# A change to a kernel

A Trainium2 kernel in raw Bass. Each change is traced through the code before it is run; then its result is given, and at the end why.

## The inputs

From the reference program:

~~~python
kernel_name = 'mk_gnn_preln_d2_gnn_r32_c0e4cc'
~~~

The reference program's inputs, by name, type and shape:

~~~text
x: float32 [3125, 256]
src: int32 [53125]
dst: int32 [53125]
edge_type_16: int32 [53125]
L0_gnn_U: float32 [4, 256, 16]
L0_gnn_Dmat: float32 [256, 256]
L0_gnn_head_w: float32 [4]
L1_gnn_relvectors: float32 [16, 256]
L1_gnn_w_ih: float32 [768, 256]
L1_gnn_w_hh: float32 [768, 256]
L1_gnn_b_ih: float32 [768]
L1_gnn_b_hh: float32 [768]
~~~

## The kernel

This version passes the check below. Parts that the changes do not touch are left out, as marked.

~~~python
import concourse.bass as bass
from concourse import mybir
from contextlib import ExitStack
FRONT = 192
PAD_NODE = 1 << 20
WINDOW = 125
TILES = 18
BIG = 1.0e30
HALO_EDGES = 128
def gnn_kernel(nc, x, edges, U, Dmat, head_w, rel, w_ih, w_hh, b_ih, b_hh, out):
    fp32, int32, bf16 = mybir.dt.float32, mybir.dt.int32, mybir.dt.bfloat16
    ALU, ACT = mybir.AluOpType, mybir.ActivationFunctionType
    AXX = mybir.AxisListType.X
    N, D = x.shape
    K, _, R = U.shape
    KR = K * R
    RELS = rel.shape[0]
    G3 = w_ih.shape[0]
    W, C = WINDOW, TILES
    NW = N // W
    SPAN = C * 128
    EP = edges.shape[1]
    E = EP - FRONT - SPAN - 256
    EF = E // W
    CH = D // 128
# ... lines 26 to 28 left out
    PAIRS = NW // 2
    EPS, THRESH = 1e-5, 0.5 * 0.1
    assert N == NW * W and NW % 2 == 1 and BLOCKS <= NW and E == EF * W and C == CHUNKS[-1][1]
    ctx = ExitStack()
    with ctx:
        def sb(name, shape, dt=fp32):
            return ctx.enter_context(nc.sbuf_tensor(name, shape, dt))
        def sem(name):
            return ctx.enter_context(nc.semaphore(name))
        zu_table = nc.dram_tensor("zu_table", [N, KR], fp32, kind="Internal").ap()
        h2_table = nc.dram_tensor("h2_table", [N, D], fp32, kind="Internal").ap()
        logit_table = nc.dram_tensor("logit_table", [K, BLOCKS * SPAN], fp32, kind="Internal").ap()
# ... lines 41 to 48 stand in the diff
        kind_col = sb("kind_col", [128, NW, C])
        ident = sb("ident", [128, 128])
        iota_w = sb("iota_w", [128, 128])
        iota_p = sb("iota_p", [128, 1])
        win_first = sb("win_first", [128, NW])
# ... lines 54 to 65 stand in the diff
            v = SH[0:p, at:at + n]
            return v if dt == fp32 else v.bitcast(dt)
        rows_i = part(3 * C, 0, NW * 128, int32)
        rows_f = part(3 * C, NW * 128, NW * 128)
        at = 2 * NW * 128
        dcur = part(W, at, EF, int32)
# ... lines 72 to 83 left out
        setup = sb("setup", [128, 3536])
        def carve(region, p, sizes):
            at, views = 0, []
            for q, size in zip(p, sizes):
                n = size if isinstance(size, int) else size[0] * size[1]
                v = region[0:q, at:at + n]
# ... lines 90 to 97 stand in the diff
        rest = sb("rest", [W, 2, KR])
# ... lines 99 to 105 stand in the diff
        tdiff = sb("tdiff", [1, NW])
        bad = sb("bad", [1, 3])
        general = sb("general", [1, 1], int32)
        hw = sb("hw", [KR, K])
# ... lines 110 to 116 stand in the diff
        relT = sb("relT", [128, CH * RELS])
        brow = sb("brow", [1, 2, G3])
        bfull = sb("bfull", [1, 4 * D])
        halo_i = sb("halo_i", [K * C, 2, HALO], int32)
        cutf = sb("cutf", [K * C, 2, HALO])
        oh = sb("oh", [128, 2, C * W])
# ... lines 123 to 129 stand in the diff
        ohk = sb("ohk", [128, C * RELS])
# ... lines 131 to 138 left out
        aggT = sb("aggT", [KR, W])
# ... lines 140 to 142 left out
        tmp = sb("tmp", [W, D])
        h2s = sb("h2s", [W, 2, D])
        banks = [ctx.enter_context(nc.psum_tensor(f"bank{i}", [128, 512], fp32)) for i in range(8)]
        def ps(i, p, a, b):
            return banks[i][0:p, a:b]
        l_dst = sem("l_dst")
        l_x = [sem(f"l_x{i}") for i in range(5)]
        l_small = sem("l_small")
        l_rows = sem("l_rows")
        l_gru = sem("l_gru")
        l_bc = [sem(f"l_bc{h}") for h in range(2)]
        l_halo = [sem(f"l_halo{h}") for h in range(2)]
        l_h2 = [sem(f"l_h2{h}") for h in range(2)]
# ... lines 156 to 168 left out
        c_ident = sem("c_ident")
        v_half = sem("v_half")
        a_cnt = sem("a_cnt")
        c_const = sem("c_const")
        c_first = sem("c_first")
        v_chk = sem("v_chk")
# ... lines 175 to 178 left out
        p_tot = sem("p_tot")
        starts_ready = sem("starts_ready")
# ... lines 181 to 186 stand in the diff
        a_head = sem("a_head")
        v_bst = sem("v_bst")
        v_mv = sem("v_mv")
        a_rstd = sem("a_rstd")
        v_nmr = sem("v_nmr")
        a_hn = sem("a_hn")
        p_hT = sem("p_hT")
# ... lines 194 to 200 stand in the diff
        oht_made = sem("oht_made")
# ... lines 202 to 224 left out
        grad_made = sem("grad_made")
        x1_made = sem("x1_made")
# ... lines 227 to 267 left out
        any_red_kept = sem("any_red_kept")
# ... lines 269 to 275 stand in the diff
        block = ctx.enter_context(nc.Block())
        def flat(t3, t, n):
            f = t3.rearrange("p a b -> p (a b)") if len(t3.shape) == 3 else t3
            return f[:, bass.ds(t * n, n)]
        def windows(eng, body):
            with eng.Fori(0, PAIRS) as i:
# ... lines 282 to 287 stand in the diff
                step(2 * i + 1, i, 1, False, False)
                step(2 * i + 2, i + 1, 0, False, False)
            step(NW - 2, PAIRS - 1, 1, False, False)
            step(NW - 1, PAIRS, 0, False, True)
        def way(eng, windowed, by_blocks):
            eng.wait_ge(flag_ready, 1)
# ... lines 294 to 297 left out
            with eng.Else():
                by_blocks()
        @block.sync
        def _(sp):
            for off, to, loaded in ((0, dcur, l_dst), (1, dnext, l_next), (HALO_EDGES + 1, dfar, l_next)):
                sp.dma_start(to, edges[1, FRONT + off:FRONT + off + E].rearrange("(p f) -> p f", p=W)).then_inc(loaded, 16)
# ... lines 304 to 315 stand in the diff
                sp.dma_start(dst_bc[h], bass.AP(edges.tensor, one.offset, [[0, W], [1, SPAN]])).then_inc(l_bc[h], 16)
                hal = edges[1, bass.ds(first + FRONT - 129, (C - 1) * 128 + HALO)]
                sp.dma_start(halo_i[:, h, :], bass.AP(edges.tensor, hal.offset,
                                                      [[128, C], [0, K], [1, HALO]])).then_inc(l_halo[h], 16)
            for i in range(5):
# ... lines 321 to 331 stand in the diff
                sp.wait_ge(st_h2, 16 * (t + 1))
                sp.sem_inc(h2s_free, 1)
# ... lines 334 to 371 left out
            def by_blocks():
# ... lines 373 to 380 left out
                with sp.Fori(0, BLOCKS) as q:
# ... lines 382 to 384 left out
                    for k in range(K):
                        if k:
                            sp.wait_ge(any_row_used, q * K + k + FREE)
                        one = logit_table[k, bass.ds(q * SPAN, SPAN)]
                        sp.dma_start(any_row, bass.AP(logit_table.tensor, one.offset, [[0, W], [1, SPAN]])).then_inc(l_any_row, 16)
                sp.wait_ge(any_most_made, BLOCKS * K * NW + FREE)
                sp.dma_start(most_table.rearrange("(t p) k -> p t k", p=W), any_most[:, :, :]).then_inc(any_most_out, 16)
                with sp.Fori(0, PAIRS) as i:
                    store_h2(2 * i, 0)
# ... lines 394 to 399 stand in the diff
        def _(pool):
            nc.gpsimd.iota(win_first[:, :], pattern=[[W, NW]], base=0, channel_multiplier=0,
                           allow_small_or_imprecise_dtypes=True).then_inc(c_first, 1)
            nc.gpsimd.memset(ident[:, :], 0.0).then_inc(c_pool, 1)
            nc.gpsimd.iota(iota_w[:, :], pattern=[[1, 128]], base=0, channel_multiplier=0,
                           allow_small_or_imprecise_dtypes=True).then_inc(c_const, 1)
            nc.gpsimd.iota(iota_p[:, :], pattern=[[0, 1]], base=0, channel_multiplier=1,
                           allow_small_or_imprecise_dtypes=True).then_inc(c_const, 1)
            nc.gpsimd.iota(node_id[:, :], pattern=[[W, NW]], base=0, channel_multiplier=1,
# ... lines 409 to 415 stand in the diff
            nc.gpsimd.affine_select(out=head_rows[:, :], in_=head_rows[:, :], compare_op=ALU.is_ge, fill=0.0,
                                    base=R * KR, pattern=[[1, KR]], channel_multiplier=-R).then_inc(c_pool, 1)
            pool.wait_ge(c_pool, 3)
            nc.gpsimd.affine_select(out=head_rows[:, :], in_=head_rows[:, :], compare_op=ALU.is_ge, fill=0.0,
                                    base=-R * KR + R - 1, pattern=[[-1, KR]], channel_multiplier=R).then_inc(c_const, 1)
            nc.gpsimd.memset(relw[:, :], 0.0).then_inc(c_const, 1)
            nc.gpsimd.memset(L[:, :, :], -BIG).then_inc(c_const, 1)
            pool.wait_ge(c_pool, 1)
            nc.gpsimd.affine_select(out=ident[:, :], in_=ident[:, :], compare_op=ALU.not_equal, fill=1.0,
                                    base=0, pattern=[[-1, 128]], channel_multiplier=1).then_inc(c_ident, 1)
            def gather(t, i, h, table, to, width, done, layer):
# ... lines 427 to 433 left out
                pool.nop(nofuse=True)
                for c, (a, b) in enumerate(CHUNKS):
                    for j in range(a, b):
                        nc.gpsimd.indirect_dma_start(
                            out=to(h, j), out_offset=None, in_=table,
# ... lines 439 to 445 stand in the diff
                windows(pool, lambda t, i, h: gather(
                    t, i, h, h2_table, lambda h, j: hg[h][:, j, :], D, g_h, 1))
            def block_gather(q, n, index, table, to):
                nc.gpsimd.tensor_copy(sidx[:, n % 2, :], index[:, bass.ds(q * C, C)]).then_inc(any_idx, 1)
                def rows():
# ... lines 451 to 456 left out
            def by_blocks():
# ... lines 458 to 480 left out
                with pool.Fori(0, BLOCKS) as q:
                    pool.wait_ge(any_red_made, q * NW + FREE)
                    pool.nop(nofuse=True)
                    a = block_gather(q, 0, sources, h2_table, lambda j: hg[0][:, j, :])
# ... lines 485 to 495 stand in the diff
            for t in range(SPLIT):
                if t:
                    dve.wait_ge(v_cnt, t)
                nc.vector.tensor_scalar(junk[:, 0:EF], dcur, float(W * t), 0.0, ALU.is_lt, ALU.add,
                                        accum_out=cnt[:, t:t + 1]).then_inc(v_cnt, 1)
# ... lines 501 to 531 stand in the diff
            nc.vector.reduce_max(bad[:, 1:2], tdiff[:, :], axis=AXX).then_inc(v_chk, 1)
            dve.wait_ge(v_chk, 6)
# ... lines 534 to 549 stand in the diff
            nc.vector.reciprocal(hst[:, 4:5], hst[:, 3:4]).then_inc(v_head, 1)
            dve.wait_ge(v_head, 4)
            nc.vector.tensor_tensor(hst[:, 5:6], hst[:, 4:5], hst[:, 2:3], ALU.mult).then_inc(v_head, 1)
# ... lines 553 to 578 stand in the diff
                o = oh[:, h, :].rearrange("p (j w) -> p j w", j=C)
                nc.vector.scalar_tensor_tensor(o, in0, win_first[:, bass.ds(t, 1)], col, ALU.add,
                                               ALU.is_equal).then_inc((oh_made, oh2_made)[layer], 1)
            def target_one_hots(t, i, h):
                dve.wait_ge(l_bc[h], 16 * (i + 1))
                nc.vector.tensor_scalar(ohT, dst_bc[h], node_id[0:W, bass.ds(t, 1)], None, ALU.is_equal).then_inc(oht_made, 1)
# ... lines 585 to 652 left out
            def weigh(t, sums):
                nc.vector.tensor_scalar(den[KR:KR + K, 0, :], sums, 1e-16, None, ALU.add).then_inc(den_made, 1)
# ... lines 655 to 657 left out
                dve.wait_ge(agg_kept, t + 1)
# ... lines 659 to 668 stand in the diff
                dve.wait_ge(stat_made, t + 1)
                dve.nop(nofuse=True)
                nc.vector.bn_aggr(mvw[:, :], stat[:, :]).then_inc(var_made, 1)
            def shift(t):
                dve.wait_ge(ln_made, 2 * t + 2)
                nc.vector.scalar_tensor_tensor(rsw[:, 2:3], mvw[:, 0:1], -1.0, rsw[:, 1:2], ALU.mult, ALU.mult).then_inc(rsw_made, 1)
# ... lines 675 to 713 left out
            def by_blocks():
# ... lines 715 to 786 left out
                def finish(t, i, h):
                    weigh(t, any_agg[KR:KR + K, bass.ds(t * W, W)])
                    renew(t)
                    shift(t)
# ... lines 791 to 794 left out
                with dve.Fori(0, BLOCKS) as q:
                    dve.nop(nofuse=True)
                    with dve.Fori(0, NW) as t:
# ... lines 798 to 803 left out
                        dve.nop(nofuse=True)
                        for c in range(CH):
                            a = any_red[:, bass.ds(t * W + c * N, W)]
# ... lines 807 to 825 stand in the diff
                nc.scalar.activation(junk2, dcur, ACT.Sign, bias=half_below[:, t:t + 1], scale=-1.0,
# ... lines 827 to 838 stand in the diff
            act.wait_ge(a_rstd, 2)
            act.wait_ge(v_nmr, 1)
            def normalise(t, h):
                act.wait_ge(p_hT, t + 1)
# ... lines 843 to 868 stand in the diff
                to = (wihT, whhT)[n]
                nc.scalar.activation(to[:, c, half * G3 // 2:(half + 1) * G3 // 2], ps(6 + g % 2, 128, 0, G3 // 2),
                                     ACT.Copy).then_inc(a_wT, 1)
            act.wait_ge(p_relT, 1)
            nc.scalar.activation(relT[:, :], ps(5, 128, 0, CH * RELS), ACT.Copy).then_inc(a_relT, 1)
            act.wait_ge(p_relw, 1)
            nc.scalar.activation(relw[0:RELS, 0:2 * D], ps(6, RELS, 0, 2 * D), ACT.Copy).then_inc(a_relw, 1)
            nc.scalar.activation(relw[0:RELS, 2 * D:3 * D], ps(7, RELS, 0, D), ACT.Copy).then_inc(a_relw, 1)
            act.sem_inc(h2s_free, CREDIT)
            def cuts(t, h):
                act.wait_ge(cut_raw, t + 1)
                nc.scalar.activation(cutf[:, h, 1:HALO], cut[:, h, 1:HALO], ACT.Copy, scale=-BIG).then_inc(cut_made, 1)
# ... lines 881 to 886 stand in the diff
# ... lines 887 to 889 left out
# ... lines 890 to 895 stand in the diff
                nc.scalar.activation(aggraw[:, :], sums, ACT.Copy).then_inc(agg_kept, 1)
            def normalise_rows(t, h):
                act.wait_ge(var_made, t + 1)
                nc.scalar.activation(rsw[:, 0:1], mvw[:, 1:2], ACT.Ln, bias=eps_col[0:W, :]).then_inc(ln_made, 1)
                act.wait_ge(ln_made, 2 * t + 1)
                nc.scalar.activation(rsw[:, 1:2], rsw[:, 0:1], ACT.Exp, scale=-0.5).then_inc(ln_made, 1)
# ... lines 902 to 904 left out
                nc.scalar.activation(h2s[:, h, :], flat(xs[:, :, :], t, D), ACT.Relu, bias=rsw[:, 2:3],
                                     scale=rsw[:, 1:2]).then_inc(h2_made, 1)
            def gru(t, i, h):
                update(t, h, [ps(c, 128, 0, W) for c in range(CH)])
            def update(t, h, sums):
# ... lines 910 to 914 left out
                for c in range(CH):
                    nc.scalar.activation(redT[:, c * W:(c + 1) * W], sums[c], ACT.Copy).then_inc(red_kept, 1)
# ... lines 917 to 920 left out
# ... lines 921 to 926 stand in the diff
                windows(act, gru)
            def by_blocks():
                with act.Fori(0, BLOCKS) as q:
                    act.wait_ge(any_dif, 2 * q + 2)
                    nc.scalar.activation(V[:, :, KR:KR + K].rearrange("p j k -> p k j"),
# ... lines 932 to 968 stand in the diff
                    last = tr(ps(h, 128, c * W, (c + 1) * W), hn[:, h, c * 128:(c + 1) * 128], ident[0:W, 0:W])
                last.then_inc(p_hT, 1)
            def project(t, h, ahead=True):
# ... lines 972 to 980 stand in the diff
            with pe.Fori(0, PAIRS) as i:
# ... lines 982 to 993 stand in the diff
# ... lines 994 to 996 left out
                for m in range(WC // 2):
                    last = tr(ps(6 + g % 2, 128, m * 128, (m + 1) * 128),
                              wrow[:, n * WC + half * WC // 2 + m, c * 128:(c + 1) * 128], ident[:, :])
# ... lines 1000 to 1011 left out
            def target_rows(t):
                pe.wait_ge(oht_made, t + 1)
                pe.wait_ge(zu3_made, 5 * t + 5)
                for c, (a, b) in enumerate(CHUNKS):
                    for j in range(a, b):
                        for m in range(3):
                            last = mm(ps(c, 128, (j - a) * KR, (j - a + 1) * KR), ohT[:, j * 128:(j + 1) * 128],
                                      zu3[:, m, :], start=m == 0, stop=m == 2)
                    last.then_inc(zd_made[c], 1)
            def relation_counts(h, a, b):
                for j in range(a, b):
                    last = mm(ps(7, RELS, 0, W), ohk[:, j * RELS:(j + 1) * RELS], oh[:, h, j * W:(j + 1) * W],
# ... lines 1024 to 1029 stand in the diff
                last.then_inc(LT_made, 1)
# ... lines 1031 to 1035 left out
                tr(ps(4, 128, 0, K * C), segmax[:, :], ident[0:K * C, 0:K * C]).then_inc(mT_made, 1)
# ... lines 1037 to 1053 stand in the diff
                pe.wait_ge(oh2_made, t + 1)
                for q, (a, b) in enumerate(CHUNKS):
# ... lines 1056 to 1093 left out
            def by_blocks():
                for counted in (any_agg_made, any_red_made):
                    pe.sem_inc(counted, FREE)
                with pe.Fori(0, BLOCKS) as q:
                    pe.wait_ge(any_V, q + 1)
                    pe.wait_ge(any_ohk, q + 1)
                    pe.nop(nofuse=True)
                    with pe.Fori(0, NW) as t:
                        n = q * NW + t
                        pe.wait_ge(any_oh, n + 1)
                        pe.wait_ge(any_agg_kept, 2 * n + FREE)
# ... lines 1105 to 1111 stand in the diff
                    with pe.Fori(0, NW) as t:
# ... lines 1113 to 1133 left out
    rows = []
    for name, before, after in (("src", 0, 0), ("dst", -1, PAD_NODE), ("edge_type_16", 0, 0)):
# ... lines 1136 to 1146 left out
~~~

## The check

Each version is built for the chip and then run in the instruction-level simulator with its race detector on. The run must end, and the outputs must be finite and agree with the reference within bounds. A version can fail by a data race, a semaphore race, a deadlock, NaN or inf, wrong values, a read of memory that it has not written, or a refusal by the build. The simulator fills memory that was never written with NaN and refuses most reads of bytes that still belong to an earlier tile.

## Change 1, to the kernel above

~~~diff
--- before.py
+++ after.py
@@ -41,8 +41,7 @@
         most_table = nc.dram_tensor("most_table", [N, K], fp32, kind="Internal").ap()
         xs = sb("xs", [W, NW, D])
         zus = sb("zus", [W, NW, KR])
-        base_all = sb("base", [128, NW * D])
-        base = base_all[0:W, :].rearrange("p (t d) -> p t d", t=NW)
+        wide = sb("wide", [128, NW * D])
         cnt_rows = sb("cnt_rows", [RELS + 1, N])
         src_col = sb("src_col", [128, NW, C], int32)
         dst_col = sb("dst_col", [128, NW, C])
@@ -54,12 +53,12 @@
         node_id = sb("node_id", [128, NW])
         ones = sb("ones", [128, 1])
         eps_col = sb("eps_col", [128, 1])
-        minus_thresh = sb("minus_thresh", [128, 1])
         starts = sb("starts", [1, NW + 2], int32)
         wihT = sb("wihT", [128, CH, G3])
         whhT = sb("whhT", [128, CH, G3])
         relw = sb("relw", [RELS + 1, 4 * D])
         UV = sb("UV", [KR, D])
+        VV = sb("VV", [128, CH, D])
         shared = sb("shared", [128, 2 * C * D])
         SH = shared[:, :]
         def part(p, at, n, dt=fp32):
@@ -90,8 +89,8 @@
                 views.append(v if isinstance(size, int) else v.rearrange("p (a b) -> p a b", a=size[0]))
                 at += n
             return views
-        Ds, DD, UVV, hn, hTs, junk, junk2 = carve(setup, (128, 128, 128, W, 128, W, W),
-                                                  ((CH, D), (CH, D), (CH, KR + D), (2, D), (2, CH * W), EF, EF))
+        Ds, DD, Us, hn, hTs, junk, junk2 = carve(setup, (128, 128, 128, W, 128, W, W),
+                                                  ((CH, D), (CH, D), (CH, KR), (2, D), (2, CH * W), EF, EF))
         wrow, = carve(setup, (128,), ((2 * G3 // 128, D),))
         layer = sb("layer", [128, 3152])
         zu3 = sb("zu3", [W, 3, KR], bf16)
@@ -99,7 +98,8 @@
         prod, V, cut = carve(layer, (128, 128, K * C), (C * KR, (C, KR + K), (2, HALO)))
         cntT, h2T, redT, rz, nn, dd, outs = carve(layer, (RELS + 1, 128, 128, W, W, W, W),
                                                   ((2, W), CH * W, CH * W, (2, 2 * D), D, D, (2, D)))
-        cnt = sb("cnt", [W, NW + 1])
+        cnt = sb("cnt", [W, NW])
+        misfits = sb("misfits", [W, 1])
         unfit = sb("unfit", [W, 2, EF])
         half_below = sb("half_below", [W, NW])
         tot = sb("tot", [1, NW + 2])
@@ -110,7 +110,7 @@
         hwcol = sb("hwcol", [KR, 1])
         hst = sb("hst", [KR, 8])
         mv = sb("mv", [W, NW, 2])
-        bst = sb("bst", [W, 2, 6])
+        bst = sb("bst", [W, NW, 6])
         rstd = sb("rstd", [W, NW])
         nmr = sb("nmr", [W, NW])
         rels = sb("rels", [RELS, D])
@@ -123,7 +123,9 @@
         any_L = oh[:, 1, 0:BLOCKS * K * C]
         any_near_i = oh[:, 1, BLOCKS * K * C:BLOCKS * (K + 1) * C].bitcast(int32)
         any_agg = setup[0:KR + K, 0:N]
-        any_red = base_all[:, 0:CH * N]
+        any_red = wide[:, 0:CH * N]
+        hrow = wide[0:W, 0:D]
+        hTw = wide[:, D:D + CH * W]
         any_most = sb("any_most", [W, NW, K])
         any_top = sb("any_top", [W, 1])
         most_e = sb("most_e", [128, C * K])
@@ -181,6 +183,7 @@
         v_rowf = sem("v_rowf")
         p_col = sem("p_col")
         a_col = sem("a_col")
+        a_rowf = sem("a_rowf")
         p_gd = sem("p_gd")
         v_gd = sem("v_gd")
         v_head = sem("v_head")
@@ -194,7 +197,14 @@
         v_hT = sem("v_hT")
         p_zub = sem("p_zub")
         v_zu = sem("v_zu")
-        a_base = sem("a_base")
+        zu_free = sem("zu_free")
+        p_flag = sem("p_flag")
+        l_rows2 = sem("l_rows2")
+        a_misfit = sem("a_misfit")
+        l_dense = sem("l_dense")
+        hrow_made = sem("hrow_made")
+        hrow_turned = sem("hrow_turned")
+        hTw_kept = sem("hTw_kept")
         p_wT = sem("p_wT")
         a_wT = sem("a_wT")
         v_bias = sem("v_bias")
@@ -269,7 +279,7 @@
         COUNTS = (4, 12, C)
         CREDIT = 2
         FREE = 1
-        SPLIT = 11
+        SPLIT = 6
         GRP = 512 // (3 * C)
         GROUPS = [(a, min(a + GRP, NW)) for a in range(0, NW, GRP)]
         WC = G3 // 128
@@ -282,6 +292,12 @@
                 body(2 * i, i, 0)
                 body(2 * i + 1, i, 1)
             body(NW - 1, PAIRS, 0)
+        def load_rows(eng, a, b, loaded):
+            with eng.Fori(a, b) as t:
+                first = eng.value_load(starts[0:1, bass.ds(t, 1)], min_val=0, max_val=E)
+                rows = edges[0, bass.ds(first + FRONT, SPAN)]
+                eng.dma_start(rows_i[:, bass.ds(t * 128, 128)],
+                              bass.AP(edges.tensor, rows.offset, [[EP, 3], [128, C], [1, 128]])).then_inc(loaded, 16)
         def overlapped(eng, step):
             step(0, 0, 0, True, False)
             with eng.Fori(0, PAIRS - 1) as i:
@@ -304,12 +320,12 @@
             for i in range(5):
                 a, b = i * NW // 5, (i + 1) * NW // 5
                 sp.dma_start(xs[:, a:b, :], x[a * W:b * W, :].rearrange("(t p) d -> p t d", p=W)).then_inc(l_x[i], 16)
+            sp.dma_start(Ds[:, :, :], Dmat.rearrange("(c p) d -> p c d", p=128)).then_inc(l_dense, 16)
+            hrow_w = head_w.rearrange("(a k) -> a k", a=1)
+            sp.dma_start(hw[:, :], bass.AP(hrow_w.tensor, 0, [[0, KR], [1, K]])).then_inc(l_dense, 16)
+            sp.dma_start(hwcol[:, :], bass.AP(hrow_w.tensor, 0, [[1, K], [0, R], [1, 1]])).then_inc(l_dense, 16)
             sp.wait_ge(starts_ready, 1)
-            with sp.Fori(0, NW) as t:
-                first = sp.value_load(starts[0:1, bass.ds(t, 1)], min_val=0, max_val=E)
-                rows = edges[0, bass.ds(first + FRONT, SPAN)]
-                sp.dma_start(rows_i[:, bass.ds(t * 128, 128)],
-                             bass.AP(edges.tensor, rows.offset, [[EP, 3], [128, C], [1, 128]])).then_inc(l_rows, 16)
+            load_rows(sp, *GROUPS[0], l_rows)
             def load_window(t, h):
                 first = sp.value_load(starts[0:1, bass.ds(t, 1)], min_val=0, max_val=E)
                 one = edges[1, bass.ds(first + FRONT, SPAN)]
@@ -321,11 +337,12 @@
                 a, b = i * NW // 5, (i + 1) * NW // 5
                 sp.wait_ge(v_zu, b)
                 sp.dma_start(zu_table[a * W:b * W, :].rearrange("(t p) d -> p t d", p=W), zus[:, a:b, :]).then_inc(st_zu, 16)
-            sp.wait_ge(a_base, NW + CREDIT)
-            for n, w in enumerate((w_ih, w_hh)):
-                sp.dma_start(wrow[:, n * WC:(n + 1) * WC, :], w.rearrange("(c p) d -> p c d", p=128)).then_inc(l_gru, 16)
-                sp.dma_start(brow[:, n, :], (b_ih, b_hh)[n].rearrange("(a d) -> a d", a=1)).then_inc(l_gru, 16)
-            sp.dma_start(rels[:, :], rel).then_inc(l_gru, 16)
+            def load_gru():
+                sp.wait_ge(v_head, 6)
+                for n, w in enumerate((w_ih, w_hh)):
+                    sp.dma_start(wrow[:, n * WC:(n + 1) * WC, :], w.rearrange("(c p) d -> p c d", p=128)).then_inc(l_gru, 16)
+                    sp.dma_start(brow[:, n, :], (b_ih, b_hh)[n].rearrange("(a d) -> a d", a=1)).then_inc(l_gru, 16)
+                sp.dma_start(rels[:, :], rel).then_inc(l_gru, 16)
             def store_h2(t, h):
                 sp.wait_ge(h2_made, t + 1)
                 sp.dma_start(h2_table[bass.ds(t * W, W), :], h2s[:, h, :]).then_inc(st_h2, 16)
@@ -394,6 +411,8 @@
                     store_h2(2 * i + 1, 1)
                 store_h2(NW - 1, 0)
                 second_layer()
+            load_rows(sp, *GROUPS[2], l_rows)
+            load_gru()
             sp.wait_ge(a_col, 9)
             way(sp, windowed, by_blocks)
         @block.gpsimd
@@ -409,7 +428,6 @@
                            allow_small_or_imprecise_dtypes=True).then_inc(c_const, 1)
             nc.gpsimd.memset(ones[:, :], 1.0).then_inc(c_const, 1)
             nc.gpsimd.memset(eps_col[:, :], EPS).then_inc(c_const, 1)
-            nc.gpsimd.memset(minus_thresh[:, :], -THRESH).then_inc(c_const, 1)
             nc.gpsimd.memset(cnt_rows[:, :], 1.0).then_inc(c_const, 1)
             nc.gpsimd.memset(head_rows[:, :], 1.0).then_inc(c_pool, 1)
             pool.wait_ge(c_pool, 2)
@@ -439,7 +457,7 @@
                             in_offset=bass.IndirectOffsetOnAxis(ap=sidx[:, h, j:j + 1], axis=0),
                         ).then_inc(done[h][c], 16)
             def windowed():
-                pool.wait_ge(a_col, len(GROUPS))
+                pool.wait_ge(a_col, 1)
                 windows(pool, lambda t, i, h: gather(
                     t, i, h, zu_table, lambda h, j: zs[h][:, j * KR:(j + 1) * KR], KR, g_zs, 0))
                 pool.wait_ge(st_h2, 16 * NW)
@@ -485,11 +503,14 @@
                     pool.wait_ge(any_idx, 4 * BLOCKS + q + 1)
                     pool.nop(nofuse=True)
                     a()
+            pool.wait_ge(starts_ready, 1)
+            load_rows(pool, *GROUPS[1], l_rows2)
             pool.wait_ge(st_zu, 16 * 5)
             way(pool, windowed, by_blocks)
         @block.vector
         def _(dve):
             dve.sem_inc(V_made, CREDIT)
+            dve.sem_inc(zu_free, CREDIT)
             dve.wait_ge(c_first, 1)
             nc.vector.tensor_scalar(half_below[:, :], win_first[0:W, :], -0.5, None, ALU.add).then_inc(v_half, 1)
             dve.wait_ge(l_dst, 16)
@@ -501,31 +522,41 @@
             dve.wait_ge(l_next, 32)
             nc.vector.tensor_tensor(unfit[:, 0, :], dcur, dnext, ALU.is_gt).then_inc(v_unfit, 1)
             nc.vector.tensor_tensor(unfit[:, 1, :], dcur, dfar, ALU.is_equal).then_inc(v_unfit, 1)
-            dve.wait_ge(p_gd, 1)
-            nc.vector.tensor_copy(DD[:, :, :].rearrange("p c d -> p (c d)"), ps(4, 128, 0, CH * D)).then_inc(v_gd, 1)
-            dve.wait_ge(l_small, 16 * (3 + CH))
-            for c in range(CH):
-                dve.wait_ge(p_gd, 2 + c)
-                nc.vector.tensor_tensor(UVV[:, c, KR:KR + D], Ds[:, c, :], ps(5 + c, 128, 0, D), ALU.subtract).then_inc(v_gd, 1)
-            dve.wait_ge(v_gd, 3)
-            nc.vector.tensor_scalar(UVV[:, :, KR:KR + D], UVV[:, :, KR:KR + D], 0.25, None, ALU.mult).then_inc(v_gd, 1)
-            dve.wait_ge(v_gd, 4)
-            dve.wait_ge(c_ident, 1)
-            for c in range(CH):
-                d = UVV[:, c, KR + c * 128:KR + (c + 1) * 128]
-                nc.vector.scalar_tensor_tensor(d, ident[:, :], 0.5, d, ALU.mult, ALU.add).then_inc(v_gd, 1)
-            dve.wait_ge(l_small, 16 * (3 + CH))
-            nc.vector.reduce_max(hst[:, 0:1], hw[:, :], axis=AXX).then_inc(v_head, 1)
-            dve.wait_ge(v_head, 1)
-            nc.vector.tensor_scalar(hst[:, 1:2], hst[:, 0:1], -1.0, None, ALU.mult).then_inc(v_head, 1)
+            for i in range(5):
+                a, b = i * NW // 5, (i + 1) * NW // 5
+                dve.wait_ge(l_x[i], 16)
+                for t in range(a, b):
+                    nc.vector.bn_stats(bst[:, t, :], xs[:, t, :]).then_inc(v_bst, 1)
+                for t in range(a, b):
+                    dve.wait_ge(v_bst, t + 1)
+                    nc.vector.bn_aggr(mv[:, t, :], bst[:, t, :]).then_inc(v_mv, 1)
             dve.wait_ge(p_tot, 1)
             nc.vector.tensor_copy(tot[:, 0:NW], ps(7, 1, 0, NW)).then_inc(v_chk, 1)
-            nc.vector.tensor_copy(bad[:, 0:1], ps(7, 1, NW, NW + 1)).then_inc(v_chk, 1)
             dve.wait_ge(v_chk, 1)
             nc.vector.tensor_scalar(tot[:, SPLIT:NW], tot[:, SPLIT:NW], float(E), 0.5, ALU.add, ALU.mult).then_inc(v_chk, 1)
-            dve.wait_ge(v_chk, 3)
+            dve.wait_ge(v_chk, 2)
             nc.vector.tensor_copy(starts[:, 0:NW], tot[:, 0:NW]).then_inc(starts_ready, 1)
+            dve.wait_ge(a_rstd, 2)
+            nc.vector.scalar_tensor_tensor(nmr[:, :], mv[:, :, 0], -1.0, rstd[:, :], ALU.mult, ALU.mult).then_inc(v_nmr, 1)
+            def turn_h(t, h):
+                dve.wait_ge(p_hT, t + 1 + CREDIT)
+                nc.vector.tensor_copy(hTs[:, h, :], ps(h, 128, 0, CH * W)).then_inc(v_hT, 1)
+            def project(t, h, ahead=True):
+                if ahead:
+                    turn_h(t + 1, 1 - h)
+                dve.wait_ge(p_zub, t + 1)
+                dve.nop(nofuse=True)
+                nc.vector.tensor_copy(flat(zus[:, :, :], t, KR), ps(2 + h, W, 0, KR)).then_inc(v_zu, 1)
+                dve.wait_ge(v_zu, t + 1)
+                dve.sem_inc(zu_free, 1)
+            turn_h(0, 0)
+            with dve.Fori(0, PAIRS) as i:
+                project(2 * i, 0)
+                project(2 * i + 1, 1)
+            project(NW - 1, 0, False)
             nc.vector.memset(tot[:, NW:NW + 1], float(E)).then_inc(v_chk, 1)
+            dve.wait_ge(p_flag, 1)
+            nc.vector.tensor_copy(bad[:, 0:1], ps(4, 1, 0, 1)).then_inc(v_chk, 1)
             dve.wait_ge(v_chk, 4)
             nc.vector.tensor_tensor(tdiff[:, :], tot[:, 1:NW + 1], tot[:, 0:NW], ALU.subtract).then_inc(v_chk, 1)
             dve.wait_ge(v_chk, 5)
@@ -534,16 +565,26 @@
             nc.vector.scalar_tensor_tensor(bad[:, 2:3], bad[:, 1:2], float(SPAN), bad[:, 0:1], ALU.is_gt, ALU.add).then_inc(v_chk, 1)
             dve.wait_ge(v_chk, 7)
             nc.vector.tensor_scalar(general[:, :], bad[:, 2:3], 0.5, None, ALU.is_gt).then_inc(flag_ready, 1)
-            for i in range(5):
-                dve.wait_ge(l_x[i], 16)
-                for t in range(i * NW // 5, (i + 1) * NW // 5):
-                    if t >= 2:
-                        dve.wait_ge(v_mv, t - 1)
-                    nc.vector.bn_stats(bst[:, t % 2, :], xs[:, t, :]).then_inc(v_bst, 1)
-                    dve.wait_ge(v_bst, t + 1)
-                    nc.vector.bn_aggr(mv[:, t, :], bst[:, t % 2, :]).then_inc(v_mv, 1)
-            dve.wait_ge(a_rstd, 2)
-            nc.vector.scalar_tensor_tensor(nmr[:, :], mv[:, :, 0], -1.0, rstd[:, :], ALU.mult, ALU.mult).then_inc(v_nmr, 1)
+            dve.wait_ge(l_dense, 48)
+            nc.vector.reduce_max(hst[:, 0:1], hw[:, :], axis=AXX).then_inc(v_head, 1)
+            dve.wait_ge(v_head, 1)
+            nc.vector.tensor_scalar(hst[:, 1:2], hst[:, 0:1], -1.0, None, ALU.mult).then_inc(v_head, 1)
+            dve.wait_ge(p_gd, 1)
+            nc.vector.tensor_copy(DD[:, :, :].rearrange("p c d -> p (c d)"), ps(4, 128, 0, CH * D)).then_inc(v_gd, 1)
+            for c in range(CH):
+                dve.wait_ge(p_gd, 2 + c)
+                nc.vector.tensor_tensor(VV[:, c, :], Ds[:, c, :], ps(2 + c, 128, 0, D), ALU.subtract).then_inc(v_gd, 1)
+            dve.wait_ge(v_gd, 3)
+            nc.vector.tensor_scalar(VV[:, :, :], VV[:, :, :], 0.25, None, ALU.mult).then_inc(v_gd, 1)
+            dve.wait_ge(v_gd, 4)
+            dve.wait_ge(c_ident, 1)
+            for c in range(CH):
+                d = VV[:, c, c * 128:(c + 1) * 128]
+                nc.vector.scalar_tensor_tensor(d, ident[:, :], 0.5, d, ALU.mult, ALU.add).then_inc(v_gd, 1)
+            for g in (1, 2):
+                a, b = GROUPS[g]
+                dve.wait_ge((l_rows, l_rows2, l_rows)[g], 16 * (GROUPS[0][1] + b - a if g == 2 else b - a))
+                nc.vector.tensor_copy(rows_f[:, a * 128:b * 128], rows_i[:, a * 128:b * 128]).then_inc(v_rowf, 1)
             dve.wait_ge(a_head, 2)
             nc.vector.reduce_sum(hst[:, 3:4], hw[:, :], axis=AXX).then_inc(v_head, 1)
             dve.wait_ge(v_head, 3)
@@ -553,26 +594,6 @@
             dve.wait_ge(v_head, 5)
             dve.wait_ge(p_gd, 4)
             nc.vector.tensor_scalar(UV[:, :], ps(4, KR, 0, D), hst[:, 5:6], None, ALU.mult).then_inc(v_head, 1)
-            def turn_h(t, h):
-                dve.wait_ge(p_hT, t + 1 + CREDIT)
-                nc.vector.tensor_copy(hTs[:, h, :], ps(h, 128, 0, CH * W)).then_inc(v_hT, 1)
-            def project(t, h, ahead=True):
-                if ahead:
-                    turn_h(t + 1, 1 - h)
-                dve.wait_ge(p_zub, t + 1)
-                dve.nop(nofuse=True)
-                nc.vector.tensor_copy(flat(zus[:, :, :], t, KR), ps(2 + h, W, 0, KR)).then_inc(v_zu, 1)
-            turn_h(0, 0)
-            with dve.Fori(0, PAIRS) as i:
-                project(2 * i, 0)
-                project(2 * i + 1, 1)
-            project(NW - 1, 0, False)
-            dve.wait_ge(l_rows, 16 * NW)
-            nc.vector.tensor_copy(rows_f, rows_i).then_inc(v_rowf, 1)
-            dve.wait_ge(l_gru, 16 * 5)
-            nc.vector.tensor_tensor(bfull[:, 0:2 * D], brow[:, 0, 0:2 * D], brow[:, 1, 0:2 * D], ALU.add).then_inc(v_bias, 1)
-            nc.vector.tensor_copy(bfull[:, 2 * D:3 * D], brow[:, 0, 2 * D:3 * D]).then_inc(v_bias, 1)
-            nc.vector.tensor_copy(bfull[:, 3 * D:4 * D], brow[:, 1, 2 * D:3 * D]).then_inc(v_bias, 1)
             def one_hots(t, h, layer):
                 in0 = iota_w[:, 0:W].unsqueeze(1).broadcast_to([128, C, W])
                 col = flat(dst_col[:, :, :], t, C).unsqueeze(2).broadcast_to([128, C, W])
@@ -659,10 +680,10 @@
                 nc.vector.tensor_tensor(aggT[:, :], aggraw[:, :], ps(4, KR, 0, W), ALU.mult).then_inc(aggT_made, 1)
             def renew(t):
                 dve.wait_ge(grad_made, t + 1)
-                nc.vector.tensor_tensor(tmp[:, :], ps(5, W, 0, D), base_all[0:W, bass.ds(t * D, D)], ALU.add).then_inc(x1_made, 1)
+                nc.vector.tensor_scalar(tmp[:, :], ps(6, W, 0, D), THRESH, 0.0, ALU.subtract, ALU.max).then_inc(x1_made, 1)
                 dve.wait_ge(x1_made, 2 * t + 1)
                 xt = flat(xs[:, :, :], t, D)
-                nc.vector.scalar_tensor_tensor(xt, tmp[:, :], 0.0, xt, ALU.max, ALU.add).then_inc(x1_made, 1)
+                nc.vector.tensor_tensor(xt, xt, tmp[:, :], ALU.add).then_inc(x1_made, 1)
                 dve.wait_ge(x1_made, 2 * t + 2)
                 dve.nop(nofuse=True)
                 nc.vector.bn_stats(stat[:, :], xt).then_inc(stat_made, 1)
@@ -807,19 +828,19 @@
                             nc.vector.tensor_tensor(a, a, ps(c, 128, 0, W), ALU.add).then_inc(any_red_kept, 1)
                 windows(dve, lambda t, i, h: mix_gates(t, h))
             dve.sem_inc(outs_free, CREDIT)
-            dve.wait_ge(c_const, 10)
+            dve.wait_ge(l_gru, 16 * 5)
+            nc.vector.tensor_tensor(bfull[:, 0:2 * D], brow[:, 0, 0:2 * D], brow[:, 1, 0:2 * D], ALU.add).then_inc(v_bias, 1)
+            nc.vector.tensor_copy(bfull[:, 2 * D:3 * D], brow[:, 0, 2 * D:3 * D]).then_inc(v_bias, 1)
+            nc.vector.tensor_copy(bfull[:, 3 * D:4 * D], brow[:, 1, 2 * D:3 * D]).then_inc(v_bias, 1)
+            dve.wait_ge(c_const, 9)
             dve.wait_ge(a_col, 9)
             way(dve, windowed, by_blocks)
         @block.scalar
         def _(act):
             nc.scalar.preload_act_table_set("natural_log_exp_and_others")
-            act.dma_start(Ds[:, :, :], Dmat.rearrange("(c p) d -> p c d", p=128)).then_inc(l_small, 16)
             for c in range(CH):
-                act.dma_start(UVV[:, c, 0:KR].rearrange("p (k r) -> p k r", k=K),
+                act.dma_start(Us[:, c, :].rearrange("p (k r) -> p k r", k=K),
                               U[:, c * 128:(c + 1) * 128, :].rearrange("k d r -> d k r")).then_inc(l_small, 16)
-            hrow = head_w.rearrange("(a k) -> a k", a=1)
-            act.dma_start(hw[:, :], bass.AP(hrow.tensor, 0, [[0, KR], [1, K]])).then_inc(l_small, 16)
-            act.dma_start(hwcol[:, :], bass.AP(hrow.tensor, 0, [[1, K], [0, R], [1, 1]])).then_inc(l_small, 16)
             act.wait_ge(l_dst, 16)
             act.wait_ge(v_half, 1)
             for t in range(SPLIT, NW):
@@ -827,12 +848,9 @@
                                      accum_out=cnt[:, t:t + 1]).then_inc(a_cnt, 1)
                 act.wait_ge(a_cnt, t - SPLIT + 1)
             act.wait_ge(v_unfit, 2)
-            nc.scalar.activation(unfit[:, :, :], unfit[:, :, :], ACT.Relu, accum_out=cnt[:, NW:NW + 1]).then_inc(a_cnt, 1)
-            act.wait_ge(v_head, 2)
-            nc.scalar.activation(hw[:, :], hw[:, :], ACT.Exp, bias=hst[:, 1:2]).then_inc(a_head, 1)
-            nc.scalar.activation(hst[:, 2:3], hwcol[:, :], ACT.Exp, bias=hst[:, 1:2]).then_inc(a_head, 1)
+            nc.scalar.activation(unfit[:, :, :], unfit[:, :, :], ACT.Relu, accum_out=misfits[:, :]).then_inc(a_misfit, 1)
             act.wait_ge(v_mv, NW)
-            act.wait_ge(c_const, 10)
+            act.wait_ge(c_const, 9)
             nc.scalar.activation(rstd[:, :], mv[:, :, 1], ACT.Ln, bias=eps_col[0:W, :]).then_inc(a_rstd, 1)
             act.wait_ge(a_rstd, 1)
             nc.scalar.activation(rstd[:, :], rstd[:, :], ACT.Exp, scale=-0.5).then_inc(a_rstd, 1)
@@ -843,26 +861,27 @@
                 act.nop(nofuse=True)
                 nc.scalar.activation(hn[:, h, :], flat(xs[:, :, :], t, D), ACT.Relu, bias=nmr[:, bass.ds(t, 1)],
                                      scale=rstd[:, bass.ds(t, 1)]).then_inc(a_hn, 1)
-            def dense_part(t, h, ahead=True):
-                if ahead:
-                    normalise(t + 2, h)
-                act.wait_ge(v_zu, t + 1)
-                act.nop(nofuse=True)
-                nc.scalar.activation(base_all[0:W, bass.ds(t * D, D)], ps(2 + h, W, KR, KR + D), ACT.Identity,
-                                     bias=minus_thresh[0:W, :]).then_inc(a_base, 1)
             normalise(0, 0)
             normalise(1, 1)
-            with act.Fori(0, PAIRS - 1) as i:
-                dense_part(2 * i, 0)
-                dense_part(2 * i + 1, 1)
-            dense_part(NW - 3, 0)
-            dense_part(NW - 2, 1, False)
-            dense_part(NW - 1, 0, False)
-            for n, to in enumerate((src_col, dst_col, kind_col)):
-                for g, (a, b) in enumerate(GROUPS):
-                    act.wait_ge(p_col, g + 1)
-                    v = ps(5 + g, 128, 0, (b - a) * 3 * C).rearrange("p (t n j) -> p t n j", n=3, j=C)
+            with act.Fori(1, PAIRS) as i:
+                normalise(2 * i, 0)
+                normalise(2 * i + 1, 1)
+            normalise(NW - 1, 0)
+            def keep_columns(g):
+                a, b = GROUPS[g]
+                act.wait_ge(p_col, g + 1)
+                v = ps(5 + g, 128, 0, (b - a) * 3 * C).rearrange("p (t n j) -> p t n j", n=3, j=C)
+                for n, to in enumerate((src_col, dst_col, kind_col)):
                     nc.scalar.activation(to[:, a:b, :], v[:, :, n, :], ACT.Copy).then_inc(a_col, 1)
+            a, b = GROUPS[0]
+            act.wait_ge(l_rows, 16 * b)
+            nc.scalar.activation(rows_f[:, 0:b * 128], rows_i[:, 0:b * 128], ACT.Copy).then_inc(a_rowf, 1)
+            keep_columns(0)
+            act.wait_ge(v_head, 2)
+            nc.scalar.activation(hw[:, :], hw[:, :], ACT.Exp, bias=hst[:, 1:2]).then_inc(a_head, 1)
+            nc.scalar.activation(hst[:, 2:3], hwcol[:, :], ACT.Exp, bias=hst[:, 1:2]).then_inc(a_head, 1)
+            keep_columns(1)
+            keep_columns(2)
             for g in range(8):
                 n, c, half = g // 4, g // 2 % 2, g % 2
                 act.wait_ge(p_wT, g + 1)
@@ -881,6 +900,7 @@
             def attend(t, i, h, first, last):
                 if not first:
                     normalise_rows(t - 1, 1 - h)
+                keep_turned(t)
                 act.wait_ge(dif_made, t + 1)
                 nc.scalar.activation(V[:, :, KR:KR + K], dif[:, :].rearrange("p (j k) -> p j k", k=K), ACT.Exp,
                                      scale=float(R) ** -0.5).then_inc(P_made, 1)
@@ -890,6 +910,17 @@
                 act.wait_ge(cnt_made, t + 1)
                 act.nop(nofuse=True)
                 nc.scalar.activation(cnt_rows[0:RELS, bass.ds(t * W, W)], ps(7, RELS, 0, W), ACT.Copy).then_inc(cnt_kept, 1)
+                if not last:
+                    dense_row(t + 1)
+            def dense_row(t):
+                if not (isinstance(t, int) and t == 0):
+                    act.wait_ge(hrow_turned, t)
+                    act.nop(nofuse=True)
+                nc.scalar.activation(hrow, flat(xs[:, :, :], t, D), ACT.Relu, bias=nmr[:, bass.ds(t, 1)],
+                                     scale=rstd[:, bass.ds(t, 1)]).then_inc(hrow_made, 1)
+            def keep_turned(t):
+                act.wait_ge(hrow_turned, t + 1)
+                nc.scalar.activation(hTw, ps(5, 128, 0, CH * W), ACT.Copy).then_inc(hTw_kept, 1)
             def keep_sums(t, sums):
                 act.wait_ge(den_made, t + 1)
                 act.nop(nofuse=True)
@@ -921,6 +952,7 @@
             def windowed():
                 cuts(0, 0)
                 act.sem_inc(cnt_kept, 1)
+                dense_row(0)
                 overlapped(act, attend)
                 normalise_rows(NW - 1, 0)
                 act.wait_ge(cnt_kept, NW + 1)
@@ -932,37 +964,31 @@
                                          dif[:, :].rearrange("p (k j) -> p k j", k=K), ACT.Exp,
                                          scale=float(R) ** -0.5).then_inc(any_P, 1)
                 def finish(t, i, h):
+                    keep_turned(t)
                     keep_sums(t, any_agg[0:KR, bass.ds(t * W, W)])
                     normalise_rows(t, h)
-                windows(act, finish)
+                dense_row(0)
+                with act.Fori(0, PAIRS) as i:
+                    finish(2 * i, i, 0)
+                    dense_row(2 * i + 1)
+                    finish(2 * i + 1, i, 1)
+                    dense_row(2 * i + 2)
+                finish(NW - 1, PAIRS, 0)
                 act.wait_ge(any_red_kept, CH * BLOCKS * NW + FREE)
                 windows(act, lambda t, i, h: update(t, h, [any_red[:, bass.ds(t * W + c * N, W)] for c in range(CH)]))
             way(act, windowed, by_blocks)
         @block.tensor
         def _(pe):
             pe.sem_inc(p_hT, CREDIT)
-            pe.sem_inc(a_base, CREDIT)
             mm, tr = nc.tensor.matmul, nc.tensor.transpose
-            pe.wait_ge(l_small, 16 * (3 + CH))
-            for a in range(CH):
-                for c in range(CH):
-                    last = mm(ps(4, 128, a * D, (a + 1) * D), Ds[:, c, a * 128:(a + 1) * 128], Ds[:, c, :],
-                              start=c == 0, stop=c == CH - 1)
-            last.then_inc(p_gd, 1)
-            pe.wait_ge(v_gd, 1)
-            for a in range(CH):
-                for c in range(CH):
-                    last = mm(ps(5 + a, 128, 0, D), DD[:, c, a * 128:(a + 1) * 128], Ds[:, c, :],
-                              start=c == 0, stop=c == CH - 1)
-                last.then_inc(p_gd, 1)
-            pe.wait_ge(v_gd, 6)
-            for c in range(CH):
-                last = mm(ps(4, KR, 0, D), UVV[:, c, 0:KR], UVV[:, c, KR:KR + D], start=c == 0, stop=c == CH - 1)
-            last.then_inc(p_gd, 1)
             pe.wait_ge(v_cnt, SPLIT)
-            pe.wait_ge(a_cnt, NW - SPLIT + 1)
-            pe.wait_ge(c_const, 10)
-            mm(ps(7, 1, 0, NW + 1), ones[0:W, :], cnt[:, :], start=True, stop=True).then_inc(p_tot, 1)
+            pe.wait_ge(a_cnt, NW - SPLIT)
+            pe.wait_ge(c_const, 9)
+            mm(ps(7, 1, 0, NW), ones[0:W, :], cnt[:, :], start=True, stop=True).then_inc(p_tot, 1)
+            pe.wait_ge(a_misfit, 1)
+            mm(ps(4, 1, 0, 1), ones[0:W, :], misfits[:, :], start=True, stop=True).then_inc(p_flag, 1)
+            pe.wait_ge(l_small, 16 * CH)
+            pe.wait_ge(c_ident, 1)
             def turn_h(t, h):
                 pe.wait_ge(a_hn, t + 1)
                 for c in range(CH):
@@ -972,9 +998,9 @@
                 if ahead:
                     turn_h(t + 1, 1 - h)
                 pe.wait_ge(v_hT, t + 1)
-                pe.wait_ge(a_base, t + 1)
+                pe.wait_ge(zu_free, t + 1)
                 for c in range(CH):
-                    last = mm(ps(2 + h, W, 0, KR + D), hTs[:, h, c * W:(c + 1) * W], UVV[:, c, :],
+                    last = mm(ps(2 + h, W, 0, KR), hTs[:, h, c * W:(c + 1) * W], Us[:, c, :],
                               start=c == 0, stop=c == CH - 1)
                 last.then_inc(p_zub, 1)
             turn_h(0, 0)
@@ -982,12 +1008,35 @@
                 project(2 * i, 0)
                 project(2 * i + 1, 1)
             project(NW - 1, 0, False)
-            pe.wait_ge(v_rowf, 1)
-            for g, (a, b) in enumerate(GROUPS):
+            def turn_rows_of_edges(g):
+                a, b = GROUPS[g]
                 for t in range(a, b):
                     last = tr(ps(5 + g, 128, (t - a) * 3 * C, (t - a + 1) * 3 * C), rows_f[:, t * 128:(t + 1) * 128],
                               ident[0:3 * C, 0:3 * C])
                 last.then_inc(p_col, 1)
+            pe.wait_ge(a_rowf, 1)
+            turn_rows_of_edges(0)
+            pe.wait_ge(l_dense, 48)
+            pe.wait_ge(v_chk, 4)
+            pe.wait_ge(v_zu, NW)
+            for a in range(CH):
+                for c in range(CH):
+                    last = mm(ps(4, 128, a * D, (a + 1) * D), Ds[:, c, a * 128:(a + 1) * 128], Ds[:, c, :],
+                              start=c == 0, stop=c == CH - 1)
+            last.then_inc(p_gd, 1)
+            pe.wait_ge(v_gd, 1)
+            for a in range(CH):
+                for c in range(CH):
+                    last = mm(ps(2 + a, 128, 0, D), DD[:, c, a * 128:(a + 1) * 128], Ds[:, c, :],
+                              start=c == 0, stop=c == CH - 1)
+                last.then_inc(p_gd, 1)
+            pe.wait_ge(v_gd, 6)
+            for c in range(CH):
+                last = mm(ps(4, KR, 0, D), Us[:, c, :], VV[:, c, :], start=c == 0, stop=c == CH - 1)
+            last.then_inc(p_gd, 1)
+            for g in (1, 2):
+                pe.wait_ge(v_rowf, g)
+                turn_rows_of_edges(g)
             pe.wait_ge(l_gru, 16 * 5)
             pe.wait_ge(a_col, 9)
             for g in range(8):
@@ -1024,6 +1073,7 @@
                               start=j == 0, stop=j == C - 1)
                 return last
             def attend(t, h, ahead):
+                turn_row(t)
                 pe.wait_ge(L_made, 3 * t + 3)
                 for s in range(3):
                     last = tr(ps(3, K * C, s * 128, (s + 1) * 128), L[:, s:s + C, :].rearrange("p j k -> p (j k)"), ident[:, :])
@@ -1037,17 +1087,27 @@
                 relation_counts(h, *COUNTS[0:2])
                 if ahead:
                     target_rows(t + 1)
+                dense_part(t)
                 pe.wait_ge(V_made, t + 1 + CREDIT)
                 for j in range(C):
                     last = mm(ps(5, KR + K, 0, W), V[:, j, :], oh[:, h, j * W:(j + 1) * W], start=j == 0, stop=j == C - 1)
                 last.then_inc(agg_made, 1)
                 relation_counts(h, *COUNTS[1:3]).then_inc(cnt_made, 1)
                 step_rows(t)
+            def turn_row(t):
+                pe.wait_ge(hrow_made, t + 1)
+                for c in range(CH):
+                    last = tr(ps(5, 128, c * W, (c + 1) * W), hrow[:, c * 128:(c + 1) * 128], ident[0:W, 0:W])
+                last.then_inc(hrow_turned, 1)
+            def dense_part(t):
+                pe.wait_ge(hTw_kept, t + 1)
+                for c in range(CH):
+                    mm(ps(6, W, 0, D), hTw[:, c * W:(c + 1) * W], VV[:, c, :], start=c == 0, stop=False)
             def step_rows(t):
                 pe.wait_ge(rec_made, t + 1)
                 mm(ps(4, KR, 0, W), head_rows[KR:KR + K, :], den[KR:KR + K, 1, :], start=True, stop=True).then_inc(wide_made, 1)
                 pe.wait_ge(aggT_made, t + 1)
-                mm(ps(5, W, 0, D), aggT[:, :], UV[:, :], start=True, stop=True).then_inc(grad_made, 1)
+                mm(ps(6, W, 0, D), aggT[:, :], UV[:, :], start=False, stop=True).then_inc(grad_made, 1)
             pe.sem_inc(red_made, CREDIT)
             def gru(t, i, h):
                 turn_rows(t, i, h)
@@ -1105,7 +1165,11 @@
                         for j in range(C):
                             mm(ps(5, KR + K, 0, W), V[:, j, :], oh[:, 0, j * W:(j + 1) * W], start=j == 0, stop=j == C - 1)
                         relation_counts(0, 0, C).then_inc(any_agg_made, 1)
-                windows(pe, lambda t, i, h: step_rows(t))
+                def finish(t, i, h):
+                    turn_row(t)
+                    dense_part(t)
+                    step_rows(t)
+                windows(pe, finish)
                 with pe.Fori(0, BLOCKS) as q:
                     pe.wait_ge(any_g, 16 * C * (4 * BLOCKS + q + 1))
                     pe.nop(nofuse=True)
~~~

### Trace

1. The diff in order.
- `base_all` becomes `wide` (same bytes); `minus_thresh` goes; `VV` is added; `UVV` becomes `Us`, so the tail of `setup` moves down.
- `cnt` loses a column and `misfits` is added. `bst` gets NW slots. `hrow` and `hTw` lie in `wide`, over bytes of `any_red`.
- New semaphores: `a_rowf`, `zu_free`, `p_flag`, `l_rows2`, `a_misfit`, `l_dense`, `hrow_made`, `hrow_turned`, `hTw_kept`. `SPLIT` is 6.
- `load_rows` splits the row loads: GROUPS[0] and GROUPS[2] on sync with `l_rows`, GROUPS[1] on gpsimd with `l_rows2`. The GRU loads wait on `v_head`.
- Pool: `c_const` loses one increment; the gather waits on `a_col` 1, not 3.
- Vector: statistics and projection come first, then the flag, Gram chain and row copies; `renew` reads bank 6.
- Scalar: the row copy of group 0, `keep_columns`, `dense_row`, `keep_turned`.
- Tensor: the flag goes to bank 4, the Gram chain to banks 4, 2, 3, `turn_row` to bank 5, `dense_part` to bank 6.

2. Constants. GRP is 512 // 54 = 9. GROUPS has three entries (`a_col` reaches 9), so GROUPS[0] is (0, 9), GROUPS[1] is (9, 18) and GROUPS[2] is (18, NW). Call its length m. `c_const` 9 matches the one removed memset.

3. Start counts. Vector makes `v_cnt` 6; scalar makes `a_cnt` NW − 6; tensor waits on exactly these. `cnt` now has NW columns, and the matmul writes NW columns of bank 7. `misfits` is written under `a_misfit` and read after `a_misfit` 1. `v_chk` runs: copy 1, scaling 2, memset 3, `bad[:, 0:1]` 4, difference 5, maximum 6, sum 7. Each wait fits.

4. Projection. Does `normalise` overrun `hn`? For t = 2 the wait is `p_hT` ≥ 3, with credit 2 plus turn 0, so slot 0 was read. The loop `Fori(1, PAIRS)` covers 2 to NW − 2, then NW − 1 follows. `zu_free` starts at 2; tensor's wait for t = 2 needs 3, given after copy 0 reached `v_zu` 1. Banks 2 and 3 are therefore free when rewritten.

5. Gram chain. Bank 4 holds the flag until `v_chk` 4, which tensor waits for before the first Gram matmul. Banks 2 and 3 wait for `v_zu` NW. `v_gd` counts 1, 2, 3, 4, 5, 6 and tensor waits on 6. Does the wait on `a_rowf` close a cycle? Scalar copies group 0 before waiting on `v_head` 2, and vector's `v_head` 1 and 2 need `l_dense` 48 and the earlier waits in vector's stream, none of which needs `a_rowf`. No cycle. Vector then makes `v_rowf` 1 and 2, and scalar's `keep_columns(1)` and `(2)` follow these.

6. `load_gru` overwrites `setup`. `v_head` 6 comes after `p_gd` 4, which comes after the last reads of `Ds`, `DD` and `Us`; tensor's wait on `v_zu` NW also covers `hn` and `hTs`. The `junk` writers were waited on before `p_tot`. Closed.

7. Row loads. Group 0: `load_rows(sp, *GROUPS[0], l_rows)` adds 9 · 16 = 144. Group 2: `load_rows(sp, *GROUPS[2], l_rows)` adds 16m to the same semaphore. The readers are `act.wait_ge(l_rows, 16 * b)`, which is 144, and the vector wait for 16 · (9 + m). The latter is the total, which only all loads can meet. The former is an intermediate value. Can group 2's increments meet it?

8. What holds the group 2 loads back? Sync's waits between are `sp.wait_ge(v_zu, b)`, the last for NW. `v_zu` NW comes from vector's last `zus` copy, from `p_zub`, from `v_hT`, from `p_hT`, from `a_hn` of `normalise(NW - 1, 0)`. None of these waits on `l_rows`. Scalar's 144 wait stands after `normalise(NW - 1, 0)` in scalar's own stream, and sync waits on nothing that follows it. Sync itself never waits on `l_rows`. So group 2 may be issued while a group 0 load is in flight, and while scalar's wait is still pending.

9. Does queue order help? Both groups are issued from the sync queue. The Trainium skill's DMA page says that completion is not FIFO per issuing engine, and that when DMAs in flight share one semaphore a wait for an earlier one can pass on the later one's engine completions. The partition dimension here is 3 · 18 rows, split over up to 16 engines that finish independently. If 8 loads and part of the ninth have landed, increments of window 18 can make up 144. Scalar would then copy `rows_i[:, 0:b * 128]` with bytes of window 8 missing. In ordinary timing group 0 lands long before, since the whole projection lies between, but no semaphore states it. The `v_zu` wait does not close this.

10. Contrast group 1: `l_rows2` has only nine increments of 16, and its wait is the total. `l_dense` 48, `l_small` 16 · CH and `l_gru` 80 are totals too. Only the 144 wait is open.

11. Pool's gather. `a_col` 1 now means only `src_col` of group 0. Window 9 reads group 1 columns; vector enters its windows only after `a_col` 9, but the reuse waits of the gather are left out. Where `zs` lies is also left out; if it overlapped `rows_f`, windows 0 and 1 would be a hazard. No judgement on unseen lines.

12. Attention, banks 5 and 6. Tensor: `turn_row(t)` writes bank 5, scalar copies it to `hTw` under `hTw_kept`, `dense_part(t)` waits on that, and only then do the `V` matmuls rewrite bank 5. `turn_row(t + 1)` follows `step_rows(t)`, whose `aggT_made` follows `agg_kept`. Bank 6 opens with `start=c == 0`, continues `start=False`, and step_rows adds with `start=False, stop=True`. For t + 1, scalar's `normalise_rows(t)` waits on `var_made` t + 1, after vector read bank 6, before `keep_turned(t + 1)`. That protects `hTw` and bank 6 both.

13. `dense_row(t + 1)` waits on `hrow_turned` t + 1, so `hrow` was read. It reads `xs` of window t + 1 before `renew(t + 1)`, which needs `grad_made` and so this product. The arithmetic, max(p − THRESH, 0) added to `xs`, equals the old form. In the block way, `dense_row` reaches NW − 1 once and the counts match. The wait cycle does not close: `dense_row(0)` precedes the first `attend`.

14. Space grows by about 2 KiB for `VV` and a little for `bst`; the total cannot be formed from the printed lines.

15. Weighing: the Gram chain, bank sharing and dense rows close. The open place is scalar's wait for 144 on `l_rows`, which increments of two unordered groups can meet. It is met ahead of the window loops and is a semaphore race by the code's ordering, even where simulated timing would give right values. The hidden placement of `zs` is a lesser, unproved risk. The forecast is a semaphore race.

Verdict before the run: it fails with a semaphore race (chance of passing: 31 in 100).

### Result

The version failed with a semaphore race.

~~~text
SemaphoreRace: SP (I-133) increments semaphore 107:l_rows from 144 to 160 and is not ordered after Activation (I-2869)'s wait for it >= 144, which can be met by SP (I-92) (incremented it to 16), SP (I-92) (incremented it to 32), SP (I-92) (incremented it to 48), SP (I-92) (incremented it to 64), SP (I-92) (incremented it to 80), SP (I-92) (incremented it to 96), SP (I-92) (incremented it to 112), SP (I-92) (incremented it to 128), SP (I-92) (incremented it to 144) and also by SP (I-92) (incremented it to 32), SP (I-92) (incremented it to 48), SP (I-92) (incremented it to 64), SP (I-92) (incremented it to 80), SP (I-92) (incremented it to 96), SP (I-92) (incremented it to 112), SP (I-92) (incremented it to 128), SP (I-92) (incremented it to 144) and this update: on hardware the wait may pass after either.
~~~

## Trying a fix

Steps 7 to 9 found this fault. SP (I-92) is the group 0 load, SP (I-133) the group 2 load, and Activation (I-2869) the wait for 144 on `l_rows`. The two groups need separate semaphores, so that each wait is for its own total.

~~~diff
--- before.py
+++ after.py
@@ -201,4 +201,5 @@
         p_flag = sem("p_flag")
         l_rows2 = sem("l_rows2")
+        l_rows3 = sem("l_rows3")
         a_misfit = sem("a_misfit")
         l_dense = sem("l_dense")
@@ -412,5 +413,5 @@
                 store_h2(NW - 1, 0)
                 second_layer()
-            load_rows(sp, *GROUPS[2], l_rows)
+            load_rows(sp, *GROUPS[2], l_rows3)
             load_gru()
             sp.wait_ge(a_col, 9)
@@ -584,5 +585,5 @@
             for g in (1, 2):
                 a, b = GROUPS[g]
-                dve.wait_ge((l_rows, l_rows2, l_rows)[g], 16 * (GROUPS[0][1] + b - a if g == 2 else b - a))
+                dve.wait_ge((l_rows2, l_rows3)[g - 1], 16 * (b - a))
                 nc.vector.tensor_copy(rows_f[:, a * 128:b * 128], rows_i[:, a * 128:b * 128]).then_inc(v_rowf, 1)
             dve.wait_ge(a_head, 2)
~~~

`l_rows` now ends at 144, and `l_rows2` and `l_rows3` end at the counts that vector awaits, so no later load can meet an earlier wait. Each copy reads only its own group's columns, and no wait is added. One more semaphore is used. The main risk is the pool's gather after `a_col` 1: if `zs` overlaps `rows_f` or `rows_i`, the race that the first fault hid appears. Passing is somewhat more likely than not. Chance of passing: 64 in 100.

The patched version passed the check.

The pass confirms that separate counts for groups 0 and 2 remove the race; the patched version was not run on a chip. The patch cures the fault: it changes which counter is awaited, drops no wait and gives up only one more semaphore. The forecast's risk over `zs` was a guess at left-out lines, and the check found no fault there. The printed code shows no further place to mend.

## Why change 1 failed

Where a wait counts DMA increments, an increment that it does not count must be ordered after that wait or after the increments that it counts. Group 2's increments of `l_rows` are ordered after neither for scalar's wait for 144, as the message reports for the update from 144 to 160. The Trainium skill's DMA page warns of the same mixing when DMAs in flight share a semaphore. On a chip the copied rows could be wrong: eight whole loads, part of the ninth and part of window 18's could pass the wait with window 8 incomplete, though the long projection makes this unlikely. Before the change the only wait was for the total, `16 * NW`.

The trace in hindsight. The forecast was right, and by the real cause. Steps 7 to 9 decided it, and they hold.

Step 11 rested on left-out lines for `zs` and the gather. The patched version keeps that code, including `a_col` 1, and its pass shows only that the check found no fault there. The same holds for the bank, dense-row, Gram and space steps (5, 12, 13, 14), whose code the repair leaves unchanged.

To carry over. When one batch of DMAs on a semaphore is split into groups with a wait after an early group, check whether a later group's increments are ordered after that wait or after the increments that it counts. If they are ordered after neither, add such an order, or give each group its own semaphore so that each wait is for its total.
